# A change to a kernel

A Trainium2 kernel in Tile for eight cores. Each change is traced through the code before it is run; then its result is given, and at the end why.

## The inputs

From the reference program:

~~~python
kernel_name = 'mk_sandwich_d2_jaxref_r4_734202'
~~~

The reference program's inputs, by name, type and shape, before any split over the cores:

~~~text
L0_attn_x: bfloat16 [4, 1024, 256]
L0_attn_Wq: bfloat16 [256, 256]
L0_attn_Wk: bfloat16 [256, 256]
L0_attn_Wv: bfloat16 [256, 256]
L0_ffn_theta: bfloat16 [256, 256]
L0_ffn_phi: bfloat16 [256, 256]
L0_ffn_theta_noise: bfloat16 [256, 256]
L0_ffn_phi_noise: bfloat16 [256, 256]
L1_attn_w_qkv: bfloat16 [3, 16, 16, 256]
L1_attn_w_o: bfloat16 [256, 256]
L1_ffn_w1_w: bfloat16 [1024, 256]
L1_ffn_w1_s: bfloat16 [1024]
L1_ffn_w2_w: bfloat16 [1024, 256]
L1_ffn_w2_s: bfloat16 [1024]
L1_ffn_h1_w: bfloat16 [1024, 1024]
L1_ffn_h1_s: bfloat16 [1024]
L1_ffn_h2_w: bfloat16 [1024, 1024]
L1_ffn_h2_s: bfloat16 [1024]
L1_ffn_w3_w: bfloat16 [256, 1024]
L1_ffn_w3_s: bfloat16 [256]
~~~

## The kernel

This version passes the check below.

~~~python
import math
from contextlib import ExitStack
import ml_dtypes
import numpy as np
import concourse.bass as bass
import concourse.tile as tile
from concourse import mybir
BF = mybir.dt.bfloat16
F32 = mybir.dt.float32
ACT = mybir.ActivationFunctionType
ALU = mybir.AluOpType
AX = mybir.AxisListType
GROUPS = [list(range(8))]
LAG = 3
EPS = 1e-5
ALL8 = ("core_a", "core_b", "hbm")
def input_shard_spec():
    return {
        "L0_attn_x": (("core_a", "core_b"), None, None),
        "L1_ffn_w1_w": (ALL8, None),
        "L1_ffn_w2_w": (ALL8, None),
        "L1_ffn_h1_w": (ALL8, None),
        "L1_ffn_h2_w": (ALL8, None),
        "L1_ffn_w3_w": (None, ALL8),
        "L1_ffn_w1_s": (ALL8,),
        "L1_ffn_w2_s": (ALL8,),
        "L1_ffn_h1_s": (ALL8,),
        "L1_ffn_h2_s": (ALL8,),
    }
def const_table():
    t = np.zeros((2, 128, 192), np.float32)
    i = np.arange(128)
    q = np.arange(64)
    for j in range(2):
        ok = (i[None, :] <= i[:, None]) if j == 1 else (i[None, :] < i[:, None])
        t[j, :, 0:128] = np.where(ok, 0.0, -1e30)
        t[j, 0:64, 128:192] = q[:, None] <= q[None, :]
        t[j, 64:128, 128:192] = (q[:, None] <= q[None, :]) if j == 1 else (q[:, None] < q[None, :])
    return t.astype(ml_dtypes.bfloat16)
def static_table():
    t = np.zeros((128, 264), np.float32)
    i = np.arange(128)
    t[:, 0:128] = np.eye(128)
    t[:, 128:256] = np.where(i[None, :] <= i[:, None], 0.0, -1e30)
    t[:, 256:264] = i[:, None] // 16 == np.arange(8)[None, :]
    return t.astype(ml_dtypes.bfloat16)
def kernel(tc, ins, outs):
    nc = tc.nc
    out = outs[0]
    V, S, P, G, D = nc.vector, nc.scalar, nc.tensor, nc.gpsimd, nc.sync
    with (
        tc.sbuf_pool(name="cst", bufs=1) as cst,
        tc.sbuf_pool(name="wk", bufs=2) as wk,
        tc.psum_pool(name="ps", bufs=1) as ps,
    ):
        def psA(shape, dt=F32, name="pa"):
            return ps.tile(shape, dt, name=name, tag="pa", bufs=3)
        def psS(shape, dt=F32, name="pS"):
            return ps.tile(shape, dt, name=name, tag="pS", bufs=2)
        def copy(eng, out, in_):
            (eng.copy if eng is S else eng.tensor_copy)(out=out, in_=in_)
        jd = D.partition_id() % 2
        pid_v = V.partition_id()
        jv = pid_v % 2
        jp = P.partition_id() % 2
        jg = G.partition_id() % 2
        ctab = nc.inline_tensor(const_table(), name="ctab")
        stab = nc.inline_tensor(static_table(), name="stab")
        xb = cst.tile([128, 4, 2, 256], BF, name="xb", tag="g0")
        x_src = ins["L0_attn_x"][0].rearrange("(w p two) d -> p w two d", p=128, two=2)
        CS = cst.tile([128, 264], BF, name="CS")
        for w in range(2):
            D.dma_start(out=xb[:, 2 * w:2 * w + 2], in_=x_src[:, 2 * w:2 * w + 2])
            if w == 0:
                D.dma_start(out=CS[:], in_=stab[:])
        ang = [cst.tile([128, 2, 512], BF, name=f"ang{n}") for n in range(2)]
        D.dma_start(out=ang[1][:, 0], in_=ins["L0_ffn_phi"].rearrange("(b p) d -> p b d", p=128))
        D.dma_start(out=ang[1][:, 1], in_=ins["L0_ffn_phi_noise"].rearrange("(b p) d -> p b d", p=128))
        C = cst.tile([128, 192], BF, name="C")
        D.dma_start(out=C[:], in_=ctab[bass.ds(jd, 1)].rearrange("o p c -> (o p) c"))
        ident = CS[:, 0:128]
        mbias = [CS[:, 128:256], C[:, 0:128]]
        hmask = CS[:, 256:264]
        mask01 = C[:, 128:192]
        def load(nm, src, shape, eng, dt=BF):
            t = cst.tile(shape, dt, name=nm)
            eng.dma_start(out=t[:], in_=src)
            return t
        e0 = cst.tile([128, 4096], BF, name="e0", tag="hs1")
        e1 = cst.tile([128, 4096], BF, name="e1", tag="hs0")
        wqk_n = e1[:, 0:1024].rearrange("p (n b d) -> p n b d", n=2, b=2)
        S.dma_start(out=wqk_n[:, 0], in_=ins["L0_attn_Wq"].rearrange("(b p) d -> p b d", p=128))
        S.dma_start(out=wqk_n[:, 1], in_=ins["L0_attn_Wk"].rearrange("(b p) d -> p b d", p=128))
        S.dma_start(out=ang[0][:, 0], in_=ins["L0_ffn_theta"].rearrange("(b p) d -> p b d", p=128))
        S.dma_start(out=ang[0][:, 1], in_=ins["L0_ffn_theta_noise"].rearrange("(b p) d -> p b d", p=128))
        wv_n = load("wv_n", ins["L0_attn_Wv"].rearrange("(b p) d -> p b d", p=128), [128, 2, 256], S)
        wqkv_n = e1[:, 2048:3584].rearrange("p (b m) -> p b m", b=6)
        D.dma_start(out=wqkv_n, in_=ins["L1_attn_w_qkv"].rearrange("q h k m -> (q h k) m").rearrange("(b p) m -> p b m", p=128))
        wo_n = load("wo_n", ins["L1_attn_w_o"].rearrange("(b p) d -> p b d", p=128), [128, 2, 256], D)
        w12_n = cst.tile([128, 2, 256], BF, name="w12_n")
        D.dma_start(out=w12_n[:, 0], in_=ins["L1_ffn_w1_w"][:])
        D.dma_start(out=w12_n[:, 1], in_=ins["L1_ffn_w2_w"][:])
        h_n = cst.tile([128, 2, 1024], BF, name="h_n", tag="g1")
        D.dma_start(out=h_n[:, 0], in_=ins["L1_ffn_h1_w"][:])
        D.dma_start(out=h_n[:, 1], in_=ins["L1_ffn_h2_w"][:])
        sc_b = cst.tile([128, 6], BF, name="sc_b")
        D.dma_start(out=sc_b[:, 4:6], in_=ins["L1_ffn_w3_s"].rearrange("(b p) -> p b", p=128))
        w3_n = load("w3_n", ins["L1_ffn_w3_w"].rearrange("(b p) i -> p b i", p=128), [128, 2, 128], D)
        for n, k in enumerate(["w1_s", "w2_s", "h1_s", "h2_s"]):
            D.dma_start(out=sc_b[:, n:n + 1], in_=ins["L1_ffn_" + k].rearrange("(p b) -> p b", b=1))
        epsb = cst.tile([128, 1], F32, name="epsb")
        V.memset(epsb[:], EPS)
        floor = cst.tile([128, 1], F32, name="floor")
        V.memset(floor[:], 2.0 ** -60)
        csT = cst.tile([128, 2, 512], BF, name="csT")
        MAGIC = 12582912.0
        bia = cst.tile([128, 2], F32, name="bia")
        G.memset(bia[:, 0:1], 0.25)
        G.memset(bia[:, 1:2], MAGIC)
        S.preload_act_table_set("silu_and_others")
        def mean_var(src, mv):
            st = wk.tile([128, 6], F32, name="st", tag="st", bufs=8)
            V.bn_stats(out=st[:], in_=src)
            V.bn_aggr(out=mv, in_=st[:])
        def rstd_of(var, n, eps=True):
            r = wk.tile([128, n], F32, name="rstd", tag="rstd", bufs=8)
            S.activation(out=r[:], in_=var, func=ACT.Ln, bias=epsb[:] if eps else 0.0)
            S.activation(out=r[:], in_=r[:], func=ACT.Exp, scale=-0.5)
            return r
        def rstd_newton(var, n, eps=True, between=lambda n: None):
            v, y, t = (wk.tile([128, n], F32, name="nw" + c, tag="nw" + c, bufs=4) for c in "vyt")
            if eps:
                V.tensor_scalar(out=v[:], in0=var, scalar1=EPS, scalar2=None, op0=ALU.add)
                var = v[:]
            between(0)
            V.tensor_scalar(out=t[:].bitcast(mybir.dt.int32), in0=var.bitcast(mybir.dt.int32), scalar1=1, scalar2=None, op0=ALU.arith_shift_right)
            between(1)
            V.tensor_scalar(out=y[:].bitcast(mybir.dt.int32), in0=t[:].bitcast(mybir.dt.int32), scalar1=-1, scalar2=0x5F3759DF, op0=ALU.mult, op1=ALU.add)
            for i in range(2):
                between(2 + 3 * i)
                V.scalar_tensor_tensor(out=t[:], in0=y[:], scalar=-0.5, in1=y[:], op0=ALU.mult, op1=ALU.mult)
                between(3 + 3 * i)
                V.tensor_tensor(out=t[:], in0=t[:], in1=var, op=ALU.mult)
                between(4 + 3 * i)
                V.scalar_tensor_tensor(out=y[:], in0=t[:], scalar=1.5, in1=y[:], op0=ALU.add, op1=ALU.mult)
            return y
        def transpose_group(blocks, dst, eng):
            pt = psA([128, len(blocks), 128], BF, name="wtp")
            for i, b in enumerate(blocks):
                P.transpose(out=pt[:, i], in_=b, identity=ident)
            copy(eng, dst, pt[:])
        wqkT = e1[:, 1024:2048].rearrange("p (n b d) -> p n b d", n=2, b=2)
        A = cst.tile([128, 2, 256], BF, name="A")
        xn = e0[:, 0:2048].rearrange("p (w s d) -> p w s d", s=2, w=4)
        xnT = e0[:, 2048:4096].rearrange("p (k s q) -> p k s q", k=2, s=2)
        GT = cst.tile([128, 2, 512], BF, name="GT")
        xo = cst.tile([128, 4, 256], BF, name="xo")
        mv0 = [cst.tile([128, 4, 2], F32, name=f"mv0{h}") for h in range(2)]
        ta, tu = ([wk.tile([128, 512], F32, name=f"ang_{c}", tag="f2k", bufs=4) for _ in range(2)] for c in "au")
        def stat(hf, i):
            mean_var(xb[:, 2 * hf + i // 2, i % 2], mv0[hf][:, i])
        def norm(hf, r0):
            for i in range(4):
                V.tensor_scalar(out=xn[:, 2 * hf + i // 2, i % 2], in0=xb[:, 2 * hf + i // 2, i % 2],
                                scalar1=mv0[hf][:, i, 0:1], scalar2=r0[:, i:i + 1], op0=ALU.subtract, op1=ALU.mult)
        def xpose(hf):
            for s in range(2):
                transpose_group([xn[:, 2 * hf + w, s, 128 * k:128 * (k + 1)] for k in range(2) for w in range(2)],
                                xnT[:, :, s, 256 * hf:256 * hf + 256].rearrange("p k (w q) -> p k w q", w=2), S)
        def turns(n):
            S.activation(out=ta[n][:], in_=ta[n][:], func=ACT.Identity, scale=1.0 / (2 * math.pi), bias=bia[:, 0:1] if n == 0 else 0.0)
            S.activation(out=tu[n][:], in_=ta[n][:], func=ACT.Identity, bias=bia[:, 1:2])
        def gram(hf):
            for jb in range(2):
                pG = psA([128, 256], name="pG")
                for ib in range(2):
                    P.matmul(out=pG[:], lhsT=A[:, ib, 128 * jb:128 * (jb + 1)],
                             rhs=xnT[:, ib, bass.ds(jp, 1), 256 * hf:256 * (hf + 1)].rearrange("p o q -> p (o q)"), start=ib == 0, stop=ib == 1)
                copy(S if jb else V, GT[:, jb, 256 * hf:256 * (hf + 1)], pG[:])
        ET = mybir.EngineType
        with tc.manual_schedule(engines={ET.Activation, ET.Pool, ET.DVE, ET.PE}):
            for n in range(2):
                transpose_group([wqk_n[:, n, ib, 128 * db:128 * (db + 1)] for db in range(2) for ib in range(2)],
                                wqkT[:, n].rearrange("p a (b q) -> p (a b) q", b=2), S)
            for n in range(2):
                G.tensor_tensor(out=ta[n][:], in0=ang[n][:, 0], in1=ang[n][:, 1], op=ALU.add)
            G.tensor_copy(out=xo[:], in_=xb[:, :, bass.ds(jg, 1)].rearrange("p w o d -> p w (o d)"))
            for i in range(4):
                stat(0, i)
            r0 = rstd_newton(mv0[0][:, :, 1], 4, between=lambda n: stat(1, n // 2) if n % 2 == 0 and n < 8 else None)
            for ib in range(2):
                pA = psA([128, 256])
                for db in range(2):
                    P.matmul(out=pA[:], lhsT=wqkT[:, 0, db, 128 * ib:128 * (ib + 1)], rhs=wqkT[:, 1, db], start=db == 0, stop=db == 1)
                S.mul(out=A[:, ib], in_=pA[:], mul=1.0 / 16)
            turns(0)
            norm(0, r0)
            xpose(0)
            r1 = rstd_newton(mv0[1][:, :, 1], 4)
            norm(1, r1)
            turns(1)
            xpose(1)
            for n in range(2):
                V.scalar_tensor_tensor(out=ta[n][:], in0=tu[n][:], scalar=-MAGIC, in1=ta[n][:], op0=ALU.add, op1=ALU.subtract)
            S.activation(out=tu[0][:], in_=ta[0][:], func=ACT.Sin, scale=-6.283185)
            sin1 = S.activation(out=csT[:, :, 256:512], in_=ta[1][:].rearrange("p (b o) -> p b o", b=2), func=ACT.Sin, scale=-6.283185)
            G.tensor_scalar(out=csT[:, :, 0:256], in0=tu[0][:].rearrange("p (b o) -> p b o", b=2), scalar1=-1.0, scalar2=None, op0=ALU.add)
            S.preload_act_table_set("natural_log_exp_and_others")
            gram(0)
            gram(1)
            last_of = {e: [i for i in nc.cur_bb.bb.instructions if i.engine == e][-1] for e in (ET.Activation, ET.Pool, ET.DVE, ET.PE)}
        def centre(dst, src, eng, nm):
            for b in range(2):
                mv = cst.tile([128, 2], F32, name=f"cm_{nm}{b}")
                mean_var(src[b], mv[:])
                eng.tensor_scalar(out=dst[b], in0=src[b], scalar1=mv[:, 0:1], scalar2=None, op0=ALU.subtract)
        def post_ln(src, res, dst, var_extra=None, rstd=rstd_of, evac=False):
            mv = wk.tile([128, 2], F32, name="mv", tag="mv", bufs=8)
            mean_var(src, mv[:])
            if evac:
                e = wk.tile([128, 256], F32, name="evac", tag="z", bufs=3)
                S.copy(out=e[:], in_=src)
                src = e[:]
            if var_extra is not None:
                V.tensor_tensor(out=mv[:, 1:2], in0=mv[:, 1:2], in1=var_extra, op=ALU.add)
            r = rstd(mv[:, 1:2], 1, eps=var_extra is None)
            V.scalar_tensor_tensor(out=dst, in0=src, scalar=r[:], in1=res, op0=ALU.mult, op1=ALU.add)
        def pre_norm_T(x, dst, eng, rstd=rstd_of):
            mv = wk.tile([128, 2], F32, name="mvp", tag="mv", bufs=8)
            mean_var(x, mv[:])
            r = rstd(mv[:, 1:2], 1)
            xnb = wk.tile([128, 256], BF, name="xnb", tag="xnb", bufs=3)
            V.tensor_scalar(out=xnb[:], in0=x, scalar1=mv[:, 0:1], scalar2=r[:], op0=ALU.subtract, op1=ALU.mult)
            transpose_group([xnb[:, 128 * k:128 * (k + 1)] for k in range(2)], dst, eng)
        x2 = [cst.tile([128, 256], F32, name=f"x2_{t}") for t in range(4)]
        x2kv = [cst.tile([128, 2, 2, 2, 64], BF, name=f"x2kv{t}") for t in range(4)]
        xs = [cst.tile([128, 2, 128], BF, name=f"xs{t}") for t in range(4)]
        xall = [cst.tile([128, 8, 256], BF, name=f"xall{t}") for t in range(4)]
        def layer0(t):
            nk = 128 * (t + 1)
            sp = psS([128, 2, 512])
            for s in range(2):
                for k in range(2):
                    P.matmul(out=sp[:, s, 0:nk], lhsT=GT[:, k, 128 * t:128 * (t + 1)], rhs=xnT[:, k, s, 0:nk], start=k == 0, stop=k == 1)
                    if k == 0:
                        P.matmul(out=sp[:, s, nk - 128:nk], lhsT=ident, rhs=mbias[s], start=False, stop=False, skip_group_check=True)
            nm = wk.tile([128, 1], F32, name="nm", bufs=4)
            V.tensor_reduce(out=nm[:], in_=sp[:, :, 0:nk], axis=AX.XY, op=ALU.max, negate=True)
            yield
            pr = wk.tile([128, 2, 512], BF, name="pr")
            sm = wk.tile([128, 1], F32, name="sm", bufs=4)
            with tc.issue_after(sin1.ins):
                S.activation(out=pr[:, :, 0:nk], in_=sp[:, :, 0:nk], func=ACT.Exp, bias=nm[:], accum_out=sm[:])
            yield
            prT = wk.tile([128, 2, 4, 128], BF, name="prT")
            pt = psA([128, 2, 4, 128], BF, name="prt")
            for s in range(2):
                for w in range(t + 1):
                    P.transpose(out=pt[:, s, w], in_=pr[:, s, 128 * w:128 * (w + 1)], identity=ident)
            for s in range(2):
                copy(V if s else S, prT[:, s, 0:t + 1], pt[:, s, 0:t + 1])
            yield
            U = wk.tile([128, 2, 128], BF, name="U")
            pu = psA([128, 2, 128], name="pu")
            for db in range(2):
                for s in range(2):
                    for w in range(t + 1):
                        P.matmul(out=pu[:, db], lhsT=xn[:, w, s, 128 * db:128 * (db + 1)], rhs=prT[:, s, w],
                                 start=(s == 0 and w == 0), stop=(s == 1 and w == t))
            copy(S, U[:], pu[:])
            yield
            py = ps.tile([128, 256], F32, name="py", tag="pa", bufs=3)
            for db in range(2):
                P.matmul(out=py[:], lhsT=U[:, db], rhs=wv[:, db], start=db == 0, stop=db == 1)
            se = wk.tile([128, 1], F32, name="se", bufs=4)
            V.tensor_scalar(out=se[:], in0=sm[:], scalar1=sm[:], scalar2=EPS, op0=ALU.mult, op1=ALU.mult)
            x1 = wk.tile([128, 256], F32, name="x1", bufs=4)
            post_ln(py[:], xo[:, t], x1[:], var_extra=se[:], evac=True)
            yield
            x1T = wk.tile([128, 2, 128], BF, name="x1T", bufs=2)
            pre_norm_T(x1[:], x1T[:], S)
            yield
            pf = psS([128, 512], name="pf")
            for k in range(2):
                P.matmul(out=pf[:], lhsT=x1T[:, k], rhs=csT[:, k], start=k == 0, stop=k == 1)
            sq = wk.tile([128, 512], F32, name="sq", tag="f2k", bufs=4)
            S.activation(out=sq[:], in_=pf[:], func=ACT.Square)
            z = wk.tile([128, 256], F32, name="z", tag="z", bufs=3)
            G.tensor_tensor(out=z[:], in0=sq[:, 0:256], in1=sq[:, 256:512], op=ALU.add)
            S.activation(out=z[:], in_=z[:], func=ACT.Ln, bias=floor[:])
            S.activation(out=z[:], in_=z[:], func=ACT.Exp, scale=0.5)
            yield
            mv = wk.tile([128, 2], F32, name="mvz", tag="mv", bufs=8)
            mean_var(z[:], mv[:])
            r = rstd_of(mv[:, 1:2], 1)
            x2s = wk.tile([128, 256], F32, name="x2s", bufs=3)
            V.scalar_tensor_tensor(out=x2s[:], in0=z[:], scalar=r[:], in1=x1[:], op0=ALU.mult, op1=ALU.add)
            sh = wk.tile([128, 1], F32, name="sh", bufs=4)
            G.tensor_tensor(out=sh[:], in0=mv[:, 0:1], in1=r[:], op=ALU.mult)
            G.tensor_scalar(out=x2[t][:], in0=x2s[:], scalar1=sh[:], scalar2=None, op0=ALU.subtract)
            yield
            pre_norm_T(x2s[:], xs[t][:], S)
            with tc.collective(replica_groups=GROUPS, shared_outs=[xall[t][:]], sems=1, stream=f"xc{t}") as cc:
                inc = cc.remote_dma_broadcast_einops(
                    xall[t][:], xs[t][:].rearrange("p k q -> p (k q)"), remote_sem=cc.sems[0], repeat="R p f -> S p R f")
                cc.wait_inc(cc.sems[0], inc, acquire=[xall[t][:]])
            V.tensor_copy(out=x2kv[t][:, :, :, 0], in_=xs[t][:].rearrange("p k (b q) -> p k b q", b=2))
            yield
            V.tensor_copy(out=x2kv[t][:, :, :, 1],
                          in_=xall[t][:].rearrange("p (a j) f -> p a j f", j=2)[:, bass.ds(pid_v // 2, 1), bass.ds(1 - jv, 1)].rearrange("p a j (k b q) -> p (a j k) b q", k=2, b=2))
            yield
        wqkvT = cst.tile([128, 2, 768], BF, name="wqkvT")
        woT = cst.tile([128, 2, 256], BF, name="woT")
        wo_c = cst.tile([128, 2, 256], BF, name="wo_c")
        send = cst.tile([128, 22, 128], BF, name="send")
        wall = cst.tile([128, 8, 22, 128], BF, name="wall")
        w3_s = cst.tile([128, 2, 128], BF, name="w3_s")
        w3_c = cst.tile([128, 2, 128], BF, name="w3_c")
        def wtp(blocks, dst, eng):
            pt = ps.tile([128, len(blocks), 128], BF, name="wtp2", tag="acc", bufs=1)
            for i, b in enumerate(blocks):
                P.transpose(out=pt[:, i], in_=b, identity=ident)
            copy(eng, dst, pt[:])
        scf = cst.tile([128, 6], F32, name="scf")
        def weights():
            V.tensor_copy(out=scf[:], in_=sc_b[:])
            V.tensor_scalar(out=w12_n[:, 0], in0=w12_n[:, 0], scalar1=scf[:, 0:1], scalar2=None, op0=ALU.mult)
            V.tensor_scalar(out=w12_n[:, 1], in0=w12_n[:, 1], scalar1=scf[:, 1:2], scalar2=0.5, op0=ALU.mult, op1=ALU.mult)
            for n in range(2):
                V.tensor_scalar(out=h_n[:, n], in0=h_n[:, n], scalar1=scf[:, 2 + n:3 + n], scalar2=None, op0=ALU.mult)
            for k in range(2):
                wtp([wqkv_n[:, b, 128 * k:128 * (k + 1)] for b in range(6)], wqkvT[:, k].rearrange("p (b q) -> p b q", b=6), S if k else V)
                yield
            wtp([wo_n[:, b, 128 * k:128 * (k + 1)] for k in range(2) for b in range(2)],
                wo_c[:].rearrange("p k (b q) -> p (k b) q", b=2), S)
            centre([woT[:, b] for b in range(2)], [wo_c[:, b] for b in range(2)], G, "wo")
            yield
            wtp([w12_n[:, n, 128 * k:128 * (k + 1)] for n in range(2) for k in range(2)], send[:, 0:4], V)
            yield
            for n in range(2):
                wtp([h_n[:, n, 128 * k:128 * (k + 1)] for k in range(8)], send[:, 4 + 8 * n:12 + 8 * n], V if n else S)
                yield
            for b in range(2):
                S.activation(out=w3_s[:, b], in_=w3_n[:, b], func=ACT.Copy, scale=scf[:, 4 + b:5 + b])
            wtp([w3_s[:, b] for b in range(2)], w3_c[:], S)
            mv3 = cst.tile([128, 2], F32, name="mv3")
            mean_var(w3_c[:].rearrange("p b q -> p (b q)"), mv3[:])
            G.tensor_scalar(out=send[:, 20:22], in0=w3_c[:], scalar1=mv3[:, 0:1], scalar2=None, op0=ALU.subtract)
            yield
        late = tc.issue_after(last_of[ET.Pool])
        late.__enter__()
        hm = cst.tile([128, 8, 128], BF, name="hm")
        G.tensor_copy(out=hm[:], in_=hmask.unsqueeze(2).to_broadcast([128, 8, 128]))
        peh = [cst.tile([128, 8, 128], BF, name=f"peh{n}") for n in range(2)]
        for n in range(2):
            G.memset(peh[n][:], 0.0)
        kT = [cst.tile([128, 2, 2, 128], BF, name=f"kT{t}") for t in range(4)]
        va = [cst.tile([128, 2, 16, 17], BF, name=f"va{t}") for t in range(4)]
        for t in range(4):
            G.memset(va[t][:], 1.0)
        late.__exit__(None, None, None)
        x3 = [cst.tile([128, 256], F32, name=f"x3_{t}") for t in range(4)]
        x3T = [cst.tile([128, 2, 256], BF, name=f"x3T{t}") for t in range(2)]
        qms = {}
        last_exp = [None]
        def qkv_q(t):
            pq = psA([128, 2, 128], name="pq")
            for T in range(2):
                for k in range(2):
                    P.matmul(out=pq[:, T], lhsT=wqkvT[:, k, 128 * T:128 * (T + 1)], rhs=xs[t][:, k], start=k == 0, stop=k == 1)
            qs = wk.tile([128, 2, 128], BF, name="qs")
            V.tensor_scalar(out=qs[:], in0=pq[:], scalar1=0.25, scalar2=None, op0=ALU.mult)
            qms[t] = qm = wk.tile([128, 2, 8, 128], BF, name="qm")
            for T in range(2):
                (V if t < 2 else G).tensor_tensor(out=qm[:, T], in0=hm[:], in1=qs[:, T].unsqueeze(1).to_broadcast([128, 8, 128]), op=ALU.mult)
        def qkv_kv(t):
            e = S if t < 2 else V
            pk = psA([128, 2, 256], name="pk")
            for T in range(2):
                for k in range(2):
                    P.matmul(out=pk[:, T], lhsT=wqkvT[:, k, 256 + 128 * T:256 + 128 * (T + 1)],
                             rhs=x2kv[t][:, k].rearrange("p b s q -> p (b s q)"), start=k == 0, stop=k == 1)
            copy(e, kT[t][:].rearrange("p T b q -> p T (b q)"), pk[:])
            pv = psA([128, 2, 256], name="pv")
            for b in range(2):
                for k in range(2):
                    P.matmul(out=pv[:, b], lhsT=x2kv[t][:, k, b].rearrange("p s q -> p (s q)"), rhs=wqkvT[:, k, 512:768], start=k == 0, stop=k == 1)
            copy(e, va[t][:, :, :, 0:16], pv[:].rearrange("p b (h c) -> p b h c", c=16))
        def attend(t, acc, hooks):
            qm = qms[t]
            units = [(kb, T) for kb in range(2 * t + 2) for T in range(2)]
            pend = []
            def scores(kb, T):
                half = kb == 2 * t + 1
                q0 = 64 if half else 0
                sp = psS([128, 8, 128], name="sp")
                for g in range(2):
                    P.matmul(out=sp[:, 4 * g:4 * g + 4, q0:128], lhsT=kT[kb // 2][:, T, kb % 2],
                             rhs=qm[:, T, 4 * g:4 * g + 4, q0:128], start=True, stop=True)
                pe = peh[T] if half else wk.tile([128, 8, 128], BF, name="pe", bufs=4)
                last_exp[0] = S.activation(out=pe[:, :, q0:128], in_=sp[:, :, q0:128], func=ACT.Exp)
                if kb >= 2 * t:
                    V.tensor_tensor(out=pe[:, :, q0:q0 + 64], in0=pe[:, :, q0:q0 + 64],
                                    in1=mask01.unsqueeze(1).to_broadcast([128, 8, 64]), op=ALU.mult)
                return pe
            def values(kb, T, pe):
                for h in range(8):
                    P.matmul(out=acc[:, 8 * T + h], lhsT=pe[:, h], rhs=va[kb // 2][:, kb % 2, 8 * T + h],
                             start=kb == 0 and T == 0 and h == 0, stop=kb == 2 * t + 1, skip_group_check=True)
            for n, (kb, T) in enumerate(units):
                pend.append((kb, T, scores(kb, T)))
                if len(pend) > 1:
                    values(*pend.pop(0))
                if n in hooks:
                    hooks[n]()
                yield
            values(*pend.pop(0))
        def finish_a(t, acc):
            rc = wk.tile([128, 16], F32, name="rc")
            V.reciprocal(out=rc[:], in_=acc[:, :, 16])
            at = wk.tile([128, 16, 16], BF, name="at")
            V.tensor_tensor(out=at[:], in0=acc[:, :, 0:16], in1=rc[:].unsqueeze(2).to_broadcast([128, 16, 16]), op=ALU.mult)
            return at[:].rearrange("p h c -> p (h c)")
        def finish_b(t, atf, rstd=rstd_of):
            aT = wk.tile([128, 2, 128], BF, name="aT")
            transpose_group([atf[:, 128 * k:128 * (k + 1)] for k in range(2)], aT[:], V)
            po = psA([128, 256], name="po")
            for k in range(2):
                P.matmul(out=po[:], lhsT=aT[:, k], rhs=woT[:, k], start=k == 0, stop=k == 1)
            post_ln(po[:], x2[t][:], x3[t][:], rstd=rstd)
        def finish_c(t, rstd=rstd_of):
            pre_norm_T(x3[t][:], x3T[t // 2][:, :, 128 * (t % 2):128 * (t % 2) + 128], V, rstd=rstd)
        hs = [cst.tile([128, 8, 512], BF, name=f"h{n}", tag=f"hs{n % 2}") for n in range(1, 3)]
        hs.insert(0, None)
        def gate(rs, t0, t1, busy=False):
            n, m = 128 * (t1 - t0), len(rs)
            c0, q0 = 128 * t0, 128 * (t0 % 2)
            if busy:
                pp = [psA([128, m, n], name=f"p{i}") for i in (1, 2)]
            else:
                p12 = psS([128, 2, 512], name="p12")
                pp = [p12[:, i, 0:m * n].rearrange("p (m n) -> p m n", m=m) for i in range(2)]
            for i in range(2):
                for j, r in enumerate(rs):
                    for k in range(2):
                        P.matmul(out=pp[i][:, j], lhsT=wall[:, r, 2 * i + k], rhs=x3T[t0 // 2][:, k, q0:q0 + n], start=k == 0, stop=k == 1)
            a = wk.tile([128, m, n], F32, name="th", tag="f2k", bufs=4)
            S.activation(out=a[:], in_=pp[0][:], func=ACT.Tanh, scale=0.5)
            V.scalar_tensor_tensor(out=a[:], in0=a[:], scalar=1.0, in1=pp[0][:], op0=ALU.add, op1=ALU.mult)
            V.tensor_tensor(out=hs[0][:, rs[0]:rs[0] + m, c0:c0 + n], in0=pp[1][:], in1=a[:], op=ALU.mult)
        def hidden(n, rs, t0, t1):
            w, m = 128 * (t1 - t0), len(rs)
            c0 = 128 * t0
            ph = psS([128, m, w], name="ph")
            for j, r in enumerate(rs):
                for k in range(8):
                    P.matmul(out=ph[:, j], lhsT=wall[:, r, 4 + 8 * n + k], rhs=hs[n][:, k, c0:c0 + w], start=k == 0, stop=k == 7)
            return S.activation(out=hs[n + 1][:, rs[0]:rs[0] + m, c0:c0 + w], in_=ph[:], func=ACT.Gelu)
        def groups(n):
            return [list(range(i, i + n)) for i in range(0, 8, n)]
        N = rstd_newton
        tail = []
        def attn_main():
            qkv_q(0)
            qkv_q(1)
            qkv_kv(0)
            qkv_kv(1)
            yield
            prev = None
            for t in range(4):
                acc = ps.tile([128, 16, 17], F32, name="acc", tag="acc", bufs=1)
                hooks = {}
                if t == 1:
                    hooks[4] = lambda: (qkv_q(2), qkv_kv(2))
                if t == 2:
                    hooks[1] = lambda: (qkv_q(3), qkv_kv(3))
                if t:
                    b = 1 if t == 3 else 3
                    hooks[b] = lambda t=t, a=prev: finish_b(t - 1, a, rstd=N)
                    hooks[b + 2] = lambda t=t: finish_c(t - 1, rstd=N)
                if t == 3:
                    hs[0] = cst.tile([128, 8, 512], BF, name="h0", tag="hs0")
                    for i, rs in enumerate(groups(2)):
                        hooks[6 + 2 * i] = lambda rs=rs: gate(rs, 0, 2, busy=True)
                yield from attend(t, acc, hooks)
                prev = finish_a(t, acc)
            tail.append(prev)
        with ExitStack() as st:
            for i in last_of.values():
                st.enter_context(tc.issue_after(i))
            wv = cst.tile([128, 2, 256], BF, name="wv")
            centre([wv[:, b] for b in range(2)], [wv_n[:, b] for b in range(2)], G, "wv")
            wgen, agen = weights(), attn_main()
            first, second = [[layer0(t) for t in p] for p in ((0, 1), (2, 3))]
            n = 0
            while first or second:
                for g in first + (second if n >= LAG else []):
                    if next(g, g) is g:
                        (first if g in first else second).remove(g)
                n += 1
                if n <= 2 or n > 7:
                    next(wgen, None)
                if not first:
                    for _ in range(4):
                        next(agen)
            for _ in wgen:
                pass
        last_send = [i for i in nc.cur_bb.bb.instructions if 'RemoteDMA' in type(i).__name__ and i.engine == ET.Pool][-1]
        with tc.issue_after(last_send), tc.collective(replica_groups=GROUPS, shared_outs=[wall[:]], sems=1, stream="wc") as cc:
            inc = cc.remote_dma_broadcast_einops(
                wall[:].rearrange("p r b q -> p r (b q)"), send[:].rearrange("p b q -> p (b q)"), remote_sem=cc.sems[0], repeat="R p f -> S p R f")
            cc.wait_inc(cc.sems[0], inc, acquire=[wall[:]])
        for _ in agen:
            pass
        with tc.issue_after(last_exp[0].ins):
            S.preload_act_table_set("gelu_and_others")
        for i, rs in enumerate(groups(4)):
            gate(rs, 2, 3)
            if i == 0:
                finish_b(3, tail[0], rstd=N)
                finish_c(3, rstd=N)
        for rs in groups(2):
            hidden(0, rs, 0, 2)
        for rs in groups(4):
            gate(rs, 3, 4)
        for rs in groups(2):
            hidden(0, rs, 2, 4)
        gat = [cst.tile([128, 8, 256], BF, name=f"gat{t}", tag=f"g{t}") for t in range(4)]
        def last(t, rstd):
            pf = ps.tile([128, 256], F32, name="pf3", tag="acc", bufs=1)
            for k in range(8):
                P.matmul(out=pf[:], lhsT=hs[2][:, k, 128 * t:128 * (t + 1)], rhs=wall[:, k, 20:22].rearrange("p b q -> p (b q)"), start=k == 0, stop=k == 7)
            o = wk.tile([128, 256], BF, name="o", bufs=4)
            post_ln(pf[:], x3[t][:], o[:], rstd=rstd)
            with tc.collective(replica_groups=GROUPS, shared_outs=[gat[t][:]], sems=1, stream=f"gc{t}") as cc:
                inc = cc.remote_dma_broadcast_einops(gat[t][:], o[:], remote_sem=cc.sems[0], repeat="R p f -> S p R f")
                cc.wait_inc(cc.sems[0], inc, acquire=[gat[t][:]])
            dst = out.rearrange("b (w p two) d -> w p b two d", p=128, two=2)[t]
            (D if t % 2 == 0 else S).dma_start(out=dst, in_=gat[t][:].rearrange("p (b two) d -> p b two d", two=2))
        todo = []
        for t0, t1 in ((0, 2), (2, 3), (3, 4)):
            for i, rs in enumerate(groups(2 // (t1 - t0) * 2 if t1 - t0 == 1 else 2)):
                g = hidden(1, rs, t0, t1)
                if i == 0:
                    for t in todo:
                        last(t, rstd_newton)
            todo = range(t0, t1)
        with tc.issue_after(g.ins):
            S.preload_act_table_set("natural_log_exp_and_others")
        last(3, rstd_of)
~~~

## The check

Each version is built for the chip and then run in the instruction-level simulator with its race detector on. The run must end, and the outputs must be finite and agree with the reference within bounds. A version can fail by a data race, a semaphore race, a deadlock, NaN or inf, wrong values, a read of memory that it has not written, or a refusal by the build. The simulator fills memory that was never written with NaN and refuses most reads of bytes that still belong to an earlier tile. Tile gives a tile its slot at its first write; tiles of one tag take their slots in the order in which the code first writes them, while other ready work may be reordered; a deadlock over slots is found when the kernel is built. The race detector takes semaphore waits and drains, with what follows from them, as order. Queue order serves between TensorE's matmuls and transposes, except in the row-tile case below; on another engine it does not order a compute instruction's write after an earlier compute instruction's read, whatever the distance. It also counts as data races, when nothing orders them, two engines on one PSUM bank and 32-partition quadrant, reads included; two matmuls from different row tiles of one tiling mode into one bank and quadrant; and two Pool instructions in which different Q7 cores both read or both write the same 16 partitions, the cores being counted from each operand's start partition. A wait on an engine's compute instruction covers its earlier compute instructions. Most reads of SBUF or PSUM bytes last written under another tensor's name are refused, padding included.

## Change 1, to the kernel above

~~~diff
--- before.py
+++ after.py
@@ -178,6 +178,7 @@
                              rhs=xnT[:, ib, bass.ds(jp, 1), 256 * hf:256 * (hf + 1)].rearrange("p o q -> p (o q)"), start=ib == 0, stop=ib == 1)
                 copy(S if jb else V, GT[:, jb, 256 * hf:256 * (hf + 1)], pG[:])
         ET = mybir.EngineType
+        dummy = cst.tile([128, 2], F32, name="dummy")
         with tc.manual_schedule(engines={ET.Activation, ET.Pool, ET.DVE, ET.PE}):
             for n in range(2):
                 transpose_group([wqk_n[:, n, ib, 128 * db:128 * (db + 1)] for db in range(2) for ib in range(2)],
@@ -185,6 +186,7 @@
             for n in range(2):
                 G.tensor_tensor(out=ta[n][:], in0=ang[n][:, 0], in1=ang[n][:, 1], op=ALU.add)
             G.tensor_copy(out=xo[:], in_=xb[:, :, bass.ds(jg, 1)].rearrange("p w o d -> p w (o d)"))
+            V.memset(dummy[:, bass.ds(jv, 1)], 0.0)
             for i in range(4):
                 stat(0, i)
             r0 = rstd_newton(mv0[0][:, :, 1], 4, between=lambda n: stat(1, n // 2) if n % 2 == 0 and n < 8 else None)
@@ -488,6 +490,7 @@
         with ExitStack() as st:
             for i in last_of.values():
                 st.enter_context(tc.issue_after(i))
+            st.enter_context(tc.manual_schedule(engines={ET.DVE, ET.Activation}))
             wv = cst.tile([128, 2, 256], BF, name="wv")
             centre([wv[:, b] for b in range(2)], [wv_n[:, b] for b in range(2)], G, "wv")
             wgen, agen = weights(), attn_main()
~~~

### Trace

1. Hunks in order.
 - Hunk 1 adds `dummy`, a `[128, 2]` F32 tile in `cst`, under its own tag.
 - Hunk 2 adds `V.memset(dummy[:, bass.ds(jv, 1)], 0.0)` between the Pool copy to `xo` and `stat(0, 0)`.
 - Hunk 3 enters `tc.manual_schedule(engines={ET.DVE, ET.Activation})` in the ExitStack round `centre(wv)`, the `layer0`, `weights` and `attn_main` trips, and the trailing `for _ in wgen`. No buffer or index there changes; DVE and ACT now keep code order inside the block, while PE and Pool do not.

2. Does the memset touch something illegal or shared? `jv` is `pid_v % 2`, a VectorE value, so the column is 0 or 1 of 2: in bounds. It writes 4 bytes per partition of fp32 SBUF. `dummy` has no other access, so nothing reads the unwritten column and nothing races. Its DVE neighbours, the `memset`s before and `bn_stats` of `stat(0, 0)` after, share no bytes with it. The growth is 32 bytes per partition, the 8 of data padded to 32. This hunk closes.

3. Can fixed code order on DVE and ACT conflict with slot release? The conflict would need a tile whose first write stands in the code before the last access of the tile whose slot it takes. Layer 0 first. Its yields are ten: after `nm`, exp, `prT`, `U`, `x1`, `x1T`, `z`, `x2`, and the two `x2kv` halves. For t=0,1 they fall on trips 0 to 9; for t=2,3 on trips 3 to 12. `pS` has bufs=2: the two `sp` of trip 0 are read by trip 1, the next two come at trip 3 and are read by trip 4, and the `pf` pair comes at trip 6. `x2s` (bufs=3) is written at trip 7 and last read at trip 8; the next pair comes at trip 10. These are released earlier in code order.

4. Do the xall waits hang? On trip 8 the sends of t=0 and t=1 are both issued; the DVE copies that read `xall` come on trip 9. Every core follows the same order, so no core's send stands behind its own wait for that send. This closes.

5. The `acc` tag has bufs=1 and is shared by `wtp` (name `wtp2`) and the attention accumulator. Count `weights()`: it advances when `n <= 2 or n > 7` after `n += 1`, so on trips 0, 1, 7, 8, 9, 10, 11. Its yields are qkv k=0, qkv k=1, wo, w12, h n=0, h n=1, w3. The w3 segment is therefore on trip 11.

6. Count `agen`. `first` yields on trips 0 to 9 and is exhausted and removed on trip 10, so trip 10 makes four `next(agen)` calls: the qkv segment, then units 0, 1 and 2 of t=0. At unit 1, `pend` holds two entries and `values(0, 0, pe)` makes the first write of `acc` for t=0. The slot is taken on trip 10, after that trip's h n=1 transposes.

7. Trip 11 runs `next(wgen, None)` before `next(agen)`. ACT gets the two `w3_s` activations, then `copy(S, w3_c, pt)`. The `pt` of `wtp([w3_s[:, b] ...], w3_c[:], S)` is the next tile of tag `acc`. Its PE transposes need the slot that `acc` of t=0 holds. Only afterwards do the `agen` calls trace unit 3's `S.activation(... Exp)`, the remaining `values`, and `finish_a(0, acc)`, whose `reciprocal` and `tensor_tensor` are the last reads of `acc`.

8. Does anything else free the slot? It would need `finish_a(0)` to run first. `finish_a(0)` needs `values` of unit 3, which needs unit 3's exp on ACT. In code order that exp stands behind `copy(S, w3_c)`. The copy waits for the w3 transposes, these wait for the slot, and the slot waits for `finish_a(0)`. That is a cycle. DVE closes a second one: `mean_var(w3_c)` precedes `V.reciprocal` in code order and waits on the same copy. Hunk 3's `tc.manual_schedule` holds ACT and DVE to code order, so neither engine can pass its head.

9. Why did the version before not meet this? There ACT and DVE were not held to code order: unit 3's exp and `finish_a(0)` could be ordered ahead of the w3 copy while the slot order `acc`, `wtp2` was kept. Hunk 3 takes that freedom away. PE being free does not help, since the order of first writes within the tag is fixed.

10. Weighing: the memset is harmless. The circular wait on tag `acc` depends on no timing; it follows from trip 11's code order on every schedule. The forecast is a slot deadlock, found while the kernel is built.

Verdict before the run: it deadlocks (chance of passing: 4 in 100).

### Result

The version deadlocked.

~~~text
concourse.bass_interp.DeadlockException: Deadlock detected!
Tile sp_967 (needed by I-968, InstMatmult from kernel.py::400) is waiting for a slot of tag 'pS' of pool 'ps' (bufs=2); all of that tag's slots are held by sp_936, sp_962.
Tile wtp2_927 (needed by I-928, InstMatmult from kernel.py::324) is waiting for a slot of tag 'acc' of pool 'ps' (bufs=1); all of that tag's slots are held by acc_853.
If the tiles on a line above must be live at the same time, raise bufs= for their tag or give some of them another tag.
Core 0, ins I-929, InstMatmult from kernel.py::324 deadlocked waiting for instruction I-928, InstMatmult from kernel.py::324 to start in instruction I-929
Core 0, ins I-930, InstTensorCopy from kernel.py::61 deadlocked waiting for instruction I-929, InstMatmult from kernel.py::324 to complete in instruction I-930
Core 0, ins I-930, InstTensorCopy from kernel.py::61 deadlocked waiting for instruction I-928, InstMatmult from kernel.py::324 to complete in instruction I-930
Core 0, ins I-933, InstBNStats from kernel.py::123 deadlocked waiting for instruction I-930, InstTensorCopy from kernel.py::61 to complete in instruction I-933
Core 0, ins I-934, InstBNStatsAggregate from kernel.py::124 deadlocked waiting for instruction I-933, InstBNStats from kernel.py::123 to complete in instruction I-934
Core 0, ins I-935, InstTensorScalarPtr from kernel.py::350 deadlocked waiting for instruction I-930, InstTensorCopy from kernel.py::61 to complete in instruction I-935
Core 0, ins I-935, InstTensorScalarPtr from kernel.py::350 deadlocked waiting for instruction I-934, InstBNStatsAggregate from kernel.py::124 to complete in instruction I-935
Core 0, ins I-939, InstActivation from kernel.py::403 deadlocked waiting for instruction I-930, InstTensorCopy from kernel.py::61 to start in instruction I-939
Core 0, ins I-940, InstTensorTensor from kernel.py::405 deadlocked waiting for instruction I-939, InstActivation from kernel.py::403 to complete in instruction I-940
[cut]
~~~

## Trying a fix

Steps 7 and 8 found it: wtp2_927 waits for tag 'acc' behind acc_853; I-928 and I-929 are the w3 transposes, I-930 copies them, and exp I-939 waits behind I-930. The pS line follows. Hunk 3 set it off; one cure to try is to let w3 precede the attention accumulator in code.

~~~diff
--- before.py
+++ after.py
@@ -502,5 +502,5 @@
                         (first if g in first else second).remove(g)
                 n += 1
-                if n <= 2 or n > 7:
+                if n <= 2 or n > 6:
                     next(wgen, None)
                 if not first:
~~~

The seven weights segments now fall on trips 0, 1, 6, 7, 8, 9 and 10, and on trip 10 w3 is traced before the first four `next(agen)` calls. Every wtp2 tile is thus read before acc of t=0 takes the slot. No tile size changes. The cut message may hide a second wait, but the tags z, x2s, pS, qm and pe all release their slots earlier in code order, so that risk looks small. Chance of passing: 87 in 100.

The patched version passed the check.

The run confirms that moving the w3 segment to trip 10, ahead of `attn_main`, closes the deadlock; nothing was run on a chip. The patch cures the fault for the check and keeps all three hunks. It gives up tracing w3 among the attention units, and five weights segments come a trip earlier. Sending the w3 transposes through `transpose_group`, in tag `pa`, is another place to mend, which no run tried. No run tested the memset alone.

## Why change 1 failed

The deciding rule is that a one-buffer tag hands its slot on in code order, so a holder's last reads, and everything they need, must not stand behind work that needs the next tile. The rule comes from the fixed order of first writes within a tag, together with the ACT and DVE order that hunk 3 imposes. Before the change those two engines were not held to code order in this block.

On a chip. The build stops while the instructions are being ordered, so no program exists and nothing reaches a chip.

The trace in hindsight. Steps 5 to 8 decided it, and they hold. Step 9's account of the original kernel is an inference from the engines left out of manual scheduling; that kernel's order is not printed. Step 3 tested `pS` on layer 0 alone, while the message also lists `pS`, with `sp_967` waiting. That wait was downstream of `acc`: the patched version changes no `pS` tile and passes. The memset was rightly dismissed, since the patched version keeps it.

To carry over. When engines are fixed to code order, count the trips of interleaved generators that share a tag, and check for each slot that nothing the holder's last reads need, nor those reads themselves, stands on such an engine behind an instruction that needs the slot's next tile.
